# A change to a kernel

A Trainium2 kernel in raw Bass. Each change is traced through the code before it is run; then its result is given, and at the end why.

## The inputs

The reference program's inputs, by name, type and shape:

~~~text
L0_attn_a_x: float32 [4, 1024, 256]
L0_attn_a_W_q: float32 [256, 256]
L0_attn_a_W_k: float32 [256, 256]
L0_attn_a_W_v: float32 [256, 256]
L0_attn_a_W_o: float32 [256, 256]
L0_attn_a_W_down_kv: float32 [256, 64]
L0_attn_a_W_up_k: float32 [64, 256]
L0_attn_a_W_up_v: float32 [64, 256]
L0_attn_b_Wq: float32 [256, 256]
L0_attn_b_Wv: float32 [256, 256]
L0_attn_b_Wg: float32 [256, 256]
L0_attn_b_Wo: float32 [256, 256]
L0_attn_b_beta: float32 [16]
L0_attn_b_ln_gamma: float32 [256]
L0_attn_b_ln_beta: float32 [256]
L0_ffn_gate_w: float32 [256, 8]
L0_ffn_w1: float32 [8, 256, 1024]
L0_ffn_w2: float32 [8, 1024, 256]
L1_attn_a_qkv_w: float32 [768, 256]
L1_attn_a_out_w: float32 [256, 256]
L1_attn_b_Wi: float32 [256, 256]
L1_attn_b_Wf: float32 [256, 256]
L1_attn_b_Wg: float32 [256, 256]
L1_attn_b_conv_i: float32 [256, 4]
L1_attn_b_conv_f: float32 [256, 4]
L1_attn_b_g_norm_weight: float32 [256]
L1_attn_b_Wo: float32 [256, 256]
L1_ffn_U1: float32 [256, 64]
L1_ffn_V1: float32 [64, 1024]
L1_ffn_b1: float32 [1024]
L1_ffn_U2: float32 [1024, 64]
L1_ffn_V2: float32 [64, 256]
L1_ffn_b2: float32 [256]
~~~

## The kernel

This version passes the check below. Parts that the changes do not touch are left out, as marked.

~~~python
import math
import numpy as np
from contextlib import ExitStack
import concourse.bass as bass
from concourse import mybir
F32 = mybir.dt.float32
F32R = mybir.dt.float32r
BF16 = mybir.dt.bfloat16
U32 = mybir.dt.uint32
ALU = mybir.AluOpType
ACT = mybir.ActivationFunctionType
AXX = mybir.AxisListType.X
ds = bass.ds
P = 128
B, T, D = 4, 1024, 256
NT = B * T // P
TB = T // P
DC = D // P
G = 4
# ... lines 20 to 23 left out
START = 4
# ... lines 25 to 33 left out
    def sem(self, name):
        s = self.nc.alloc_semaphore(f"{self.name}_{name}")
        self.sems.append(s)
        self.all_sems.append(s)
        return s
# ... lines 39 to 54 left out
    def __init__(self, ph, X, ident, hT, ps_t, buffers=1):
        self.nc, self.X, self.ident, self.hT, self.ps_t, self.buffers = ph.nc, X, ident, hT, ps_t, buffers
# ... lines 57 to 111 left out
def skewed_turns(eng, turn):
    with eng.Fori(0, B - 1) as b:
        for h in range(2):
            turn(b * 2 + h, h, True, True)
    turn(NG - 2, 0, True, False)
    turn(NG - 1, 1, False, False)
# ... lines 118 to 133 left out
        self.tiles = self.u1, self.v1, v1_top, v1_rest, self.bias1, self.u2, self.v2, self.bias2
# ... lines 135 to 149 left out
        self.tiles = [ph.sb(n, [P, DC, D]) for n in ("wi", "wf", "wg", "wo")]
# ... lines 151 to 158 left out
def low_rank_ffn(nc, ph, X, ident, W, out=None, following=None):
# ... lines 160 to 180 left out
    with nc.Block() as block:
# ... lines 182 to 281 left out
        def _(pe):
# ... lines 283 to 296 left out
            def hidden(g, m):
# ... lines 298 to 303 left out
                for j in range(2):
                    half = slice(j * R, (j + 1) * R)
# ... lines 306 to 355 left out
def retention(nc, ph, X, ident, a, acc, raw):
# ... lines 357 to 362 left out
    S = ph.sb("S", [P, DC, GT])
# ... lines 364 to 374 left out
    sums = Rounded(ph, X, acc, raw)
# ... lines 376 to 389 left out
    with nc.Block() as block:
# ... lines 391 to 397 left out
        def _(pool):
# ... lines 399 to 402 left out
            def turn(g, more):
# ... lines 404 to 409 left out
            with pool.Fori(0, NG - 2) as g:
                turn(g, True)
            for g in (NG - 2, NG - 1):
                turn(g, False)
        @block.vector
        def _(dve):
# ... lines 416 to 435 left out
            def turn(g, h, following, more):
# ... lines 437 to 465 left out
            skewed_turns(dve, turn)
        @block.scalar
        def _(act):
# ... lines 469 to 484 left out
            def turn(g, h, following, more):
# ... lines 486 to 496 left out
            skewed_turns(act, turn)
        @block.tensor
        def _(pe):
# ... lines 500 to 521 left out
            def turn(g, h, following, more):
# ... lines 523 to 561 left out
            skewed_turns(pe, turn)
def gated_recurrence(nc, ph, X, ident, W):
# ... lines 564 to 592 left out
    with nc.Block() as block:
# ... lines 594 to 597 left out
        def _(pool):
# ... lines 599 to 602 left out
            def turn(g, more):
# ... lines 604 to 609 left out
            with pool.Fori(0, NG - 2) as g:
                turn(g, True)
            for g in (NG - 2, NG - 1):
                turn(g, False)
        @block.vector
        def _(dve):
# ... lines 616 to 633 left out
            def turn(g, h, following, more):
# ... lines 635 to 661 left out
            skewed_turns(dve, turn)
        @block.scalar
        def _(act):
# ... lines 665 to 694 left out
            def turn(g, h, following, more):
# ... lines 696 to 713 left out
            skewed_turns(act, turn)
        @block.tensor
        def _(pe):
# ... lines 717 to 733 left out
            def turn(g, h, following, more):
# ... lines 735 to 759 left out
            skewed_turns(pe, turn)
def expert_ffn(nc, ph, X, ident, a, raw, then):
    E, FF = a["L0_ffn_w1"].shape[0], a["L0_ffn_w1"].shape[2]
# ... lines 763 to 796 left out
def route(nc, ph, X, ident, a, E, R, C, KT, h_rows, acc, idxT, gT, raw):
# ... lines 798 to 804 left out
    sc, ex, pr = (ph.sb(n, [P, TB, B, E]) for n in ("sc", "ex", "pr"))
    mx, sm, rc = (ph.sb(n, [P, TB, B]) for n in ("mx", "sm", "rc"))
    PR = [ph.sb(f"PR{i}", [2 * R, TH]) for i in range(2)]
    vals, idx = ph.sb("vals", [2 * R, KT]), ph.sb("idx", [2 * R, KT], U32)
    rowf = ph.sb("rowf", [2 * R, KT])
    both = ph.sb("both", [P, 2, C, 2 * R])
# ... lines 811 to 813 left out
    ps_x = ph.ps("ps_x", [P, TB, B, E])
# ... lines 815 to 822 left out
    x_tr, x_ok, e_ok, p_ok = ph.sem("x_tr"), ph.sem("x_ok"), ph.sem("e_ok"), ph.sem("p_ok")
# ... lines 824 to 826 left out
    with nc.Block() as block:
# ... lines 828 to 855 left out
        def _(dve):
# ... lines 857 to 870 left out
            wide = lambda m: m[:, :, :].rearrange("p j b -> p (j b)").unsqueeze(2).to_broadcast([P, TB * B, E])
            flat = lambda m: m[:, :, :, :].rearrange("p j b e -> p (j b) e")
            dve.wait_ge(x_tr, START + 1)
            nc.vector.tensor_copy(flat(sc), flat(ps_x))
# ... lines 875 to 878 left out
            dve.wait_ge(e_ok, START + 1)
# ... lines 880 to 886 left out
            for r in range(KT // 8):
                now, after, eight = PR[r % 2], PR[(r + 1) % 2], slice(8 * r, 8 * r + 8)
# ... lines 889 to 892 left out
                if r < KT // 8 - 1:
                    nc.vector.match_replace(after[:, :], vals[:, eight], now[:, :], -1.0).then_inc(struck, 1)
# ... lines 895 to 913 left out
        def _(act):
# ... lines 915 to 923 left out
            nc.scalar.activation(ex[:, :, :, :], sc[:, :, :, :], ACT.Exp).then_inc(e_ok, 1)
# ... lines 925 to 927 left out
        def _(pe):
            pe.wait_ge(weights, 48)
            def score(g):
                pe.wait_ge(ln.hTok, START + (g + 1) * DC)
                pe.wait_ge(s_sb, START + g)
                for c in range(DC):
                    i = nc.tensor.matmul(ps_s[0:E, :], gate_w[:, c, :], hT[:, c, ds(g * GT, GT)],
                                         start=(c == 0), stop=(c == DC - 1))
                i.then_inc(s_mm, 1)
            ln.tensor(pe, 0)
            with pe.Fori(0, NG // 2 - 1) as p:
                for s in range(2):
                    ln.tensor(pe, p * 2 + s + 1, 1 - s)
                    score(p * 2 + s)
            ln.tensor(pe, NG - 1, 1)
            score(NG - 2)
            score(NG - 1)
            pe.wait_ge(s_sb, START + NG)
            for b in range(B):
                for j in range(TB):
                    i = nc.tensor.transpose(ps_x[:, j % G * 2 + j // G, b, :], scT[:, (b * TB + j) * P:(b * TB + j + 1) * P],
# ... lines 949 to 966 left out
def experts(nc, ph, ident, E, C, M, h_rows, acc, idxT, gT, raw, then):
# ... lines 968 to 990 left out
    def quarter(s, k):
        if k < 2:
            return [t[:, k, :] for t in (raw.w1, *w1p[s])]
        half = slice((k - 2) * M // 2, (k - 1) * M // 2)
        return [t[:, half, :] for t in (raw.w2, *w2p[s])]
    def expert_turns(eng, turn):
        for s in range(2):
            turn(s, s, s == 0, False)
        with eng.Fori(1, EP - 1) as ep:
            for s in range(2):
                turn(ep * 2 + s, s, False, False)
        for s in range(2):
            turn(E - 2 + s, s, False, s == 1)
    cells = lambda t, e: t[:, :, :].rearrange("p c (b e) -> p b c e", e=E)[:, :, :, ds(e, 1)]
    with nc.Block() as block:
# ... lines 1006 to 1073 left out
        def _(dve):
# ... lines 1075 to 1098 left out
            def turn(e, s, first, last):
# ... lines 1100 to 1110 left out
            expert_turns(dve, turn)
        @block.scalar
        def _(act):
# ... lines 1114 to 1129 left out
            def turn(e, s, first, last):
# ... lines 1131 to 1140 left out
            expert_turns(act, turn)
        @block.tensor
        def _(pe):
# ... lines 1144 to 1151 left out
            def turn(e, s, first, last):
# ... lines 1153 to 1183 left out
            expert_turns(pe, turn)
# ... lines 1185 to 1199 left out
        self.A = ph.sb("sums", [P, NT - 2 * G, D])
# ... lines 1201 to 1250 left out
def attention_decay(nc, ph, X, ident, a):
# ... lines 1252 to 1254 left out
    with ExitStack() as own:
        V = ph.sb("V", [P, B, H, TB, HD + 1])
# ... lines 1257 to 1261 left out
def attention_window(nc, name, X, ident, a, raw, held, late):
    qparts = nc.dram_tensor(f"{name}_qparts", (B * D, PARTS, T), BF16, kind="Internal").ap()
    kparts = nc.dram_tensor(f"{name}_kparts", (B * D, PARTS, TB * KBLK + NGL), BF16, kind="Internal").ap()
    OD = nc.dram_tensor(f"{name}_OD", (2, 2, B * H // 2, HD, GT), F32, kind="Internal").ap()
    OS = nc.dram_tensor(f"{name}_OS", (B * H // 2, 4, GT), F32, kind="Internal").ap()
    with ExitStack() as own:
        V = Phase(nc, own, name).sb("V", [P, B, H, TB, HD + 1])
# ... lines 1269 to 1280 left out
class SplitSets:
# ... lines 1282 to 1312 left out
    def sync(self, sp, g):
        s, b, h = g % 2, g // 2, g % 2
        def cols(k):
            return slice(P if k == 3 and h == 0 else 0, GT - P if k == 1 and h == 1 else GT)
# ... lines 1317 to 1329 left out
def project_latent(nc, ph, X, ident, a, parts, V):
# ... lines 1331 to 1349 left out
    consts, wl_mm, table_ok = ph.sem("consts"), ph.sem("wl_mm"), ph.sem("table_ok")
# ... lines 1351 to 1358 left out
    with nc.Block() as block:
# ... lines 1360 to 1388 left out
        def _(dve):
# ... lines 1390 to 1398 left out
            dve.wait_ge(table_ok, START + 2)
# ... lines 1400 to 1415 left out
        def _(act):
            ln.scalar(act, 0, 0)
            act.wait_ge(tabled, 32)
            for n, table in enumerate((falls, grows)):
                nc.scalar.mul(table[:, :], table[:, :], D ** 0.25 * math.exp(0.01 * (T // 2 - n))).then_inc(table_ok, 1)
# ... lines 1421 to 1479 left out
class SplitBlocks:
# ... lines 1481 to 1531 left out
    def sync(self, sp, g):
        s, b, h = g % 2, g // 2, g % 2
        def out(t, n, lo, tile, w):
            rows = t[b * D:(b + 1) * D, n, lo:lo + w].rearrange("(h c i) t -> c h i t", c=DC, i=HD // 2)
# ... lines 1536 to 1546 left out
def project_rotary(nc, ph, X, ident, raw, qparts, kparts, V):
# ... lines 1548 to 1562 left out
    with nc.Block() as block:
# ... lines 1564 to 1585 left out
        def _(dve):
# ... lines 1587 to 1590 left out
            def products(g, s):
                h, u = g % 2, 2 * g + s
                now = slice(h * GT, (h + 1) * GT)
# ... lines 1594 to 1611 left out
                total(g, 0)
                products(g, 1)
                if g < NG - 2:
                    ln.vector_rows(dve, g + 2)
                total(g, 1)
            split.vector(dve, NG - 1)
        @block.scalar
        def _(act):
            act.wait_ge(raw.next_in, loaded)
            for odd in range(2):
                nc.scalar.copy(wp[:, :, :, odd, :],
                               w[:, :, 0:2 * D].rearrange("p c (s n two) -> p c s n two", s=2, two=2)[:, :, :, :, odd]
                               ).then_inc(wp_ok, 1)
            ln.scalar(act, 0, 0)
            act.wait_ge(sin_in, 64)
            nc.scalar.mul(sin[:, 0, :], sin[:, 0, :], -1.0).then_inc(sin_ok, 1)
            for g in range(NG):
                b, h = g // 2, g % 2
                if g < NG - 1:
                    ln.scalar(act, g + 1, 1 - h)
                if g:
                    split.scalar_second(act, g - 1)
                for k in range(G // 2):
                    act.wait_ge(v_mm, START + g * (G // 2) + k + 1)
                    for j in range(2):
                        nc.scalar.copy(V[:, b, :, h * G + 2 * k + j, 0:HD],
                                       ps_v[:, j, :].rearrange("p (h d) -> p h d", h=H)).then_inc(v_ok, 1)
                split.scalar_first(act, g)
            split.scalar_second(act, NG - 1)
        @block.tensor
        def _(pe):
            keep_dense(nc, ident, ps_q[1][:, 0, :], 5)
            ln.tensor(pe, 0)
            pe.wait_ge(wp_ok, START + 2)
            for g in range(NG):
                h = g % 2
                pe.wait_ge(ln.hTok, START + (g + 1) * DC)
                for s in range(2):
                    pe.wait_ge(ab_ok, START + 2 * (g - 1) + s + 1)
                    for c in range(DC):
                        for k in range(DC):
                            i = nc.tensor.matmul(ps_q[s][:, c, :], wp[:, k, s, c, :], hT[:, h, k, :],
                                                 start=(k == 0), stop=(k == DC - 1))
                    i.then_inc(q_mm, 1)
                    if s == 0 and g < NG - 1:
                        ln.tensor(pe, g + 1)
                for k in range(G // 2):
                    pe.wait_ge(v_ok, START + g * G + 2 * k)
                    for j in range(2):
                        t = (2 * k + j) * P
                        for c in range(DC):
                            i = nc.tensor.matmul(ps_v[:, j, :], hT[:, h, c, t:t + P], w[:, c, 2 * D:3 * D],
                                                 start=(c == 0), stop=(c == DC - 1))
                    i.then_inc(v_mm, 1)
def heads_decay(nc, ph, ident, a, parts, V, OD):
    NP = B * H // 2
    U = 2 * TB
    AHEAD = U + 14
    TURN = AHEAD - U - 2
    NPB, NSD, NX = 12, 3, 3
    plus = [[ph.sb(f"plus_{n}{i}", [P, T], F32R) for n in "qk"] for i in range(4)]
    minus = [[ph.sb(f"minus_{n}{i}", [P, T], F32R) for n in "qk"] for i in range(2)]
    ones = ph.sb("ones", [2, T])
    table = ph.sb("table", [P, 2 * T - P])
    seen = ph.sb("seen", [P, P])
    SD = [ph.sb(f"SD{i}", [P, T]) for i in range(NSD)]
    DG = [ph.sb(f"DG{i}", [P, U, P]) for i in range(3)]
    mx = [ph.sb(f"mx{i}", [P, U]) for i in range(3)]
    NM = ph.sb("NM", [U, P])
    NMp = [[ph.sb(f"NM_{n}{i}", [U, P], F32R) for n in ("top", "rest")] for i in range(2)]
    PM = [ph.sb(f"PM{i}", [P, GT]) for i in range(NPB)]
    OE = [ph.sb(f"OE{i}", [P, GT]) for i in range(2)]
    ps_s = [ph.ps(f"ps_s{i}", [P, 2, GT]) for i in range(2)]
    ps_x = [ph.ps(f"ps_x{i}", [P, GT]) for i in range(NX)]
    ps_v = ph.ps("ps_v", [P, GT])
    tabled, oned = ph.dma_sem("tabled"), ph.dma_sem("oned")
    plus_in = [ph.dma_sem(f"plus_in{i}") for i in range(4)]
    minus_in = [ph.dma_sem(f"minus_in{i}") for i in range(2)]
    rows_in = [ph.dma_sem(f"rows_in{i}") for i in range(2)]
    out_to = [ph.dma_sem(f"out_to{i}") for i in range(2)]
# ... lines 1692 to 1705 stand in the diff
    ROWS = 8 * 16
    with nc.Block() as block:
        @block.sync
        def _(sp):
            ph.start(sp)
            def load(p, which, tiles, done):
                qs, ks = (slice(0, T - P), slice(P, T)) if which else (slice(0, T), slice(0, T))
                n = T - P if which else T
                for r in range(2):
                    rows = slice((2 * p + r) * HD, (2 * p + r + 1) * HD)
                    q, k = (t[:, :].bitcast(F32) for t in tiles)
                    z = r * 64
                    sp.dma_start(q[z:z + 2 * HD, qs], parts[which, rows, :, qs].rearrange("d n t -> (d n) t")
                                 ).then_inc(done, 16)
                    sp.dma_start(q[z + 2 * HD:z + 3 * HD, qs], parts[which, rows, 0, qs]).then_inc(done, 16)
                    sp.dma_start(k[z:z + 2 * HD, ks], parts[2 + which, rows, 0:1, ks].to_broadcast([HD, 2, n])
                                 ).then_inc(done, 16)
                    sp.dma_start(k[z + 2 * HD:z + 3 * HD, ks], parts[2 + which, rows, 1, ks]).then_inc(done, 16)
            def maxima(p):
                sp.wait_ge(nr_ok, START + p + 1)
                for r in range(2):
                    for n in range(2):
                        for q in (plus[p % 4][0], minus[p % 2][0]):
                            z = r * 64 + SROW + n
                            sp.dma_start(q[z:z + 1, :].bitcast(F32).rearrange("a (t q) -> a t q", t=TB),
                                         NMp[p % 2][n][r * TB:(r + 1) * TB, :].bitcast(F32)).then_inc(rows_in[p % 2], 16)
            def store(p):
                sp.wait_ge(ov_ok, START + p + 1)
                for j in range(4):
                    sp.dma_start(OD[j // 2, j % 2, p, :, :], OE[p % 2][j * 32:j * 32 + HD, :]
                                 ).then_inc(out_to[p % 2], 16)
                sp.dma_start(OS[p, :, :], OE[p % 2][HD:P:32, :]
                             ).then_inc(out_to[p % 2], 16)
            load(0, 0, plus[0], plus_in[0])
            load(1, 0, plus[1], plus_in[1])
            load(0, 1, minus[0], minus_in[0])
            load(2, 0, plus[2], plus_in[2])
            maxima(0)
            for p in range(NP):
                if p >= 1:
                    sp.wait_ge(x_mm, START + use_of(p * U - 1, 1) + 1)
                if p + 3 < NP:
                    load(p + 3, 0, plus[(p + 3) % 4], plus_in[(p + 3) % 4])
                if p + 1 < NP:
                    load(p + 1, 1, minus[(p + 1) % 2], minus_in[(p + 1) % 2])
                if p >= 1:
                    store(p - 1)
                if p + 1 < NP:
                    maxima(p + 1)
            store(NP - 1)
            for s in range(2):
                sp.wait_ge(out_to[s], 5 * 16 * (NP // 2))
        @block.gpsimd
        def _(pool):
            nc.gpsimd.memset(ones[:, :], 1.0).then_inc(ones_ok, 1)
            def rest_of(p):
                pool.wait_ge(e_ok, START + turn_use(p) + 1)
                nc.gpsimd.tensor_tensor(NMp[p % 2][1][:, :], NM[:, :], NMp[p % 2][0][:, :].bitcast(F32),
                                        ALU.subtract).then_inc(nr_ok, 1)
            for i in range(N):
                p, t, r = i // U, i % U // 2, 1 - i % 2
                pool.wait_ge(m_ok, START + i + 1)
                nc.gpsimd.tensor_tensor(DG[p % 3][:, r * TB + t, :], SD[i % NSD][:, t * P:(t + 1) * P],
                                        mx[p % 3][:, r * TB + t:r * TB + t + 1].to_broadcast([P, P]),
                                        ALU.subtract).then_inc(dg_ok, 1)
                if i % U == 3 and p:
                    rest_of(p - 1)
            rest_of(NP - 1)
        @block.vector
        def _(dve):
            nc.vector.memset(ps_v[:, :], 0.0).then_inc(zero_ok, 1)
            nc.vector.memset(table[:, 0:T - P], 1.0)
            dve.wait_ge(table_ok, START + 1)
            nc.vector.scalar_tensor_tensor(table[:, T - P:T], seen[:, :], 1.0, table[:, T - P:T],
                                           ALU.add, ALU.max)
            dve.drain()
            for i in range(N):
                p, t, r = i // U, i % U // 2, 1 - i % 2
                dve.wait_ge(s_mm, START + i + 1)
                if i >= NSD:
                    dve.wait_ge(dg_ok, START + i + 1 - NSD)
                nc.vector.tensor_tensor_reduce(SD[i % NSD][:, :],
                                               ps_s[i % 2][:, :, :].rearrange("p a n -> p (a n)"),
                                               table[:, (TB - 1 - t) * P:(TB - 1 - t) * P + T], 1.0, -3e38,
                                               ALU.mult, ALU.max, accum_out=mx[p % 3][:, r * TB + t:r * TB + t + 1]
                                               ).then_inc(m_ok, 1)
        @block.scalar
        def _(act):
            def negated(p):
                u = turn_use(p)
                act.wait_ge(x_mm, START + u + 1)
                if p >= 2:
                    act.wait_ge(rows_in[p % 2], ROWS * (p // 2))
                if p:
                    act.wait_ge(nr_ok, START + p)
# ... lines 1801 to 1809 stand in the diff
            def collect(p):
                act.wait_ge(pv_mm, START + (p + 1) * TB)
                if p >= 2:
                    act.wait_ge(out_to[p % 2], 5 * 16 * (p // 2))
                nc.scalar.copy(OE[p % 2][:, :], ps_v[:, :]).then_inc(ov_ok, 1)
            act.dma_start(table[:, T - P:], a["decay"][:, T - P:]).then_inc(tabled, 16)
            act.dma_start(seen[:, :], a["masks"][:, 0:P]).then_inc(tabled, 16)
            act.wait_ge(tabled, 32)
            nc.scalar.activation(table[:, T - P:], table[:, T - P:], ACT.Square, scale=D ** 0.5).then_inc(table_ok, 1)
            act.wait_ge(ones_ok, START + 1)
            for _, k in plus + minus:
                for r in range(2):
                    act.dma_start(k[r * 64 + SROW:r * 64 + MROW, :].bitcast(F32), ones[:, :]).then_inc(oned, 16)
            negated(0)
            for i in range(N):
                if (i + TURN) % U == 0 and (i + TURN) // U < NP:
                    negated((i + TURN) // U)
                exps(i)
                if i % U == 1 and i >= U:
                    collect(i // U - 1)
            collect(NP - 1)
        @block.tensor
        def _(pe):
            def score(i, half):
                p, t, r = i // U, i % U // 2, 1 - i % 2
                q, k = plus[p % 4]
                if half == 0:
                    if i % U == 0:
                        pe.wait_ge(plus_in[p % 4], LOADS * (p // 4 + 1))
                    if i >= 2:
                        pe.wait_ge(m_ok, START + i - 1)
                x = nc.tensor.matmul(ps_s[i % 2][:, half, :], q[at(r), t * P:(t + 1) * P],
                                     k[at(r), half * GT:(half + 1) * GT], start=True, stop=True)
                if half == 1:
                    x.then_inc(s_mm, 1)
            def turned(p):
                u = turn_use(p)
                pe.wait_ge(m_ok, START + (p + 1) * U)
# ... lines 1848 to 1857 stand in the diff
                    pe.wait_ge(e_ok, START + u + 1 - NX)
                bank = ps_x[u % NX]
                cut = min(max(t - half * G, 0), G) * P
                after = min(max(t + 1 - half * G, 0), G) * P
                for (q, k), lo, hi in ((minus[p % 2], 0, cut), (plus[p % 4], after, GT)):
# ... lines 1863 to 1882 stand in the diff
                                             PM[w % NPB][:, :], start=(t == 0), stop=(t == TB - 1),
                                             tile_position=(0, j * 32))
                x.then_inc(pv_mm, 1)
            keep_dense(nc, ident, ps_x[NX - 1][:, :], 10)
            for i in range(AHEAD):
                for half in range(2):
                    score(i, half)
                nc.tensor.matmul(ps_x[NX - 1][:, 0:2 * P], ident[:, :],
                                 ident[:, :].unsqueeze(1).to_broadcast([P, 2, P]), start=True, stop=True)
                if i == U + 2:
                    turned(0)
            pe.wait_ge(oned, 16 * 12)
            pe.wait_ge(zero_ok, START + 1)
            for i in range(N):
# ... lines 1897 to 1911 stand in the diff
def heads_window(nc, ph, ident, a, qparts, kparts, V, out):
    OD, OS = out
    NP = B * H // 2
    U = 2 * TB
    AHEAD = 2 * U + U // 2
    NST, NS, NX = 5, 3, 4
    WS = 2 * KBLK
    LATE = 2
    Q = [ph.sb(f"Q{i}", [P, 2, T], BF16) for i in range(NST)]
    KX = TB * KBLK
    KW = KX + NGL
    K = [ph.sb(f"K{i}", [P, 2, KX + 32], BF16) for i in range(NST)]
    table = ph.sb("table", [P, 2, WS])
    near = ph.sb("near", [P, P])
    signs = ph.sb("signs", [P, 3, P])
    hide = ph.sb("hide", [P, 2, GT], BF16)
    same = ph.sb("same", [P, P], BF16)
    SD = [ph.sb(f"SD{i}", [P, WS]) for i in range(NS)]
    mx = [ph.sb(f"mx{i}", [P, U]) for i in range(3)]
    NM, NR = ph.sb("NM", [U, P]), ph.sb("NR", [U, P])
    NMp = [[ph.sb(f"NM_{n}{i}", [U, P], BF16) for n in range(PARTS)] for i in range(2)]
    PM = [ph.sb(f"PM{i}", [P, U // 2, GT]) for i in range(2)]
    PG = [ph.sb(f"PG{i}", [P, GT]) for i in range(2)]
    VG = ph.sb("VG", [P, NP, P])
    OE = [ph.sb(f"OE{i}", [P, GT]) for i in range(2)]
    ps_s = [ph.ps(f"ps_s{i}", [P, GT]) for i in range(NS)]
    ps_x = [ph.ps(f"ps_x{i}", [P, GT]) for i in range(NX)]
    ps_v = ph.ps("ps_v", [P, GT])
    tabled, globals_in = ph.dma_sem("tabled"), ph.dma_sem("globals_in")
    st_in = [ph.dma_sem(f"st_in{i}") for i in range(NST)]
    rows_in = [ph.dma_sem(f"rows_in{i}") for i in range(2)]
    out_to = [ph.dma_sem(f"out_to{i}") for i in range(2)]
    ones_ok, clear_ok = ph.sem("ones_ok"), ph.sem("clear_ok")
    sign_ok, sign_mm, hide_ok = ph.sem("sign_ok"), ph.sem("sign_mm"), ph.sem("hide_ok")
    s_mm, m_ok, x_mm, e_ok = ph.sem("s_mm"), ph.sem("m_ok"), ph.sem("x_mm"), ph.sem("e_ok")
    nr_ok, pv_mm, ov_ok = ph.sem("nr_ok"), ph.sem("pv_mm"), ph.sem("ov_ok")
    N = NP * U
    MAXIMA, GLOBALS = 7, 4
    def use_of(p, k):
        return LATE + 10 * p - max(p - (NP - LATE), 0) + k - (k > MAXIMA and p >= NP - LATE)
    def score_use(p, r, block):
        return use_of(p, (0, 2, 5, 8)[block] + r)
    def global_use(p):
        return use_of(p, GLOBALS)
    def turn_use(p):
        return use_of(p - LATE, MAXIMA) if p >= LATE else p
    def last_use(p):
        return score_use(p, 1, 3)
    LOADS = 9 * 16
    ROWS = 2 * PARTS * 16
    with nc.Block() as block:
        @block.sync
        def _(sp):
            ph.start(sp)
            def load(p):
                s = p % NST
                q, k, done = Q[s], K[s], st_in[s]
                rows = slice(2 * p * HD, 2 * (p + 1) * HD)
                both = lambda t: t.rearrange("(r d) t -> d r t", r=2)
                sp.dma_start(q[0:3 * HD, :, :], qparts[rows, :, :].rearrange("(r d) n t -> (d n) r t", r=2)
                             ).then_inc(done, 16)
                sp.dma_start(q[5 * HD:6 * HD, :, :], both(qparts[rows, 0, :])).then_inc(done, 16)
                sp.dma_start(k[5 * HD:6 * HD, :, 0:KW], both(kparts[rows, 2, :])).then_inc(done, 16)
                for r in range(2):
                    one = slice((2 * p + r) * HD, (2 * p + r + 1) * HD)
                    sp.dma_start(k[0:3 * HD, r, 0:KW], kparts[one, 0:1, :].to_broadcast([HD, 3, KW])
                                 ).then_inc(done, 16)
                    sp.dma_start(q[3 * HD:5 * HD, r, :], qparts[one, 0:2, :]).then_inc(done, 16)
                    sp.dma_start(k[3 * HD:5 * HD, r, 0:KW], kparts[one, 1:2, :].to_broadcast([HD, 2, KW])
                                 ).then_inc(done, 16)
            def store(p):
                sp.wait_ge(ov_ok, START + p + 1)
                for j in range(4):
                    sp.dma_start(OD[j // 2, j % 2, p, :, :], OE[p % 2][j * 32:j * 32 + HD, :]
                                 ).then_inc(out_to[p % 2], 16)
                sp.dma_start(OS[p, :, :], OE[p % 2][HD:P:32, :]).then_inc(out_to[p % 2], 16)
            for p in range(NST):
                load(p)
            sp.wait_ge(clear_ok, START + 3 + NST)
            for half in range(2):
# ... lines 1992 to 1996 left out
            for p in range(NP):
                if p + NST < NP:
                    sp.wait_ge(x_mm, START + last_use(p) + 1)
# ... lines 2000 to 2006 left out
        def _(pool):
# ... lines 2008 to 2015 left out
            def maxima(p):
                pool.wait_ge(e_ok, START + turn_use(p) + 1)
                top, mid, low = NMp[p % 2]
                nc.gpsimd.tensor_tensor(NR[:, :], NM[:, :], top[:, :], ALU.subtract).then_inc(nr_ok, 1)
                pool.wait_ge(nr_ok, START + 3 * p + 1)
                nc.gpsimd.tensor_copy(mid[:, :], NR[:, :]).then_inc(nr_ok, 1)
                pool.wait_ge(nr_ok, START + 3 * p + 2)
                nc.gpsimd.tensor_tensor(low[:, :], NR[:, :], mid[:, :], ALU.subtract).then_inc(nr_ok, 1)
                pool.wait_ge(nr_ok, START + 3 * p + 3)
                for n in range(PARTS):
                    for r in range(2):
                        pool.dma_start(Q[p % NST][96 + n:97 + n, r, :].rearrange("a (t q) -> a t q", t=TB),
                                       NMp[p % 2][n][r * TB:(r + 1) * TB, :]).then_inc(rows_in[p % 2], 16)
# ... lines 2029 to 2031 left out
        def _(dve):
# ... lines 2033 to 2036 left out
            for i in range(N):
                p, t, r = i // U, i % U // 2, 1 - i % 2
                n = WS if t else P
                mask = near[:, :] if t == 0 else table[:, 1 if t >= 2 else 0, :]
                dve.wait_ge(s_mm, START + i + 1)
                nc.vector.tensor_tensor_reduce(SD[i % NS][:, 0:n], ps_s[i % NS][:, 0:n], mask, 1.0, -3e38,
                                               ALU.add, ALU.max,
                                               accum_out=mx[p % 3][:, r * TB + t:r * TB + t + 1]).then_inc(m_ok, 1)
        @block.scalar
        def _(act):
            masks = a["masks"].rearrange("p (m k) -> p m k", m=3)
            act.dma_start(near[:, :], masks[:, 0, 0:P]).then_inc(tabled, 16)
# ... lines 2049 to 2052 left out
            def negated(p):
                u = turn_use(p)
                act.wait_ge(x_mm, START + u + 1)
                if p >= 2:
                    act.wait_ge(rows_in[p % 2], ROWS * (p // 2))
                if p:
                    act.wait_ge(nr_ok, START + 3 * p)
                nc.scalar.activation(NMp[p % 2][0][:, :], ps_x[u % NX][0:U, 0:P], ACT.Copy, scale=-1.0)
                nc.scalar.activation(NM[:, :], ps_x[u % NX][0:U, 0:P], ACT.Copy, scale=-1.0).then_inc(e_ok, 1)
            def exps(p, r, blk):
                u = score_use(p, r, blk)
                n = GT if blk < 3 else GT - P
                act.wait_ge(x_mm, START + u + 1)
                if p >= 2:
                    act.wait_ge(pv_mm, START + p - 1)
                nc.scalar.activation(PM[p % 2][:, 2 * blk + r, 0:n], ps_x[u % NX][:, 0:n], ACT.Exp, scale=HD ** -0.5
                                     ).then_inc(e_ok, 1)
            def global_exps(p):
                u = global_use(p)
                act.wait_ge(x_mm, START + u + 1)
                nc.scalar.activation(PG[p % 2][:, 2 * P:], ps_x[u % NX][:, 2 * P:], ACT.Exp, scale=HD ** -0.5)
                nc.scalar.activation(PG[p % 2][64:P, 0:2 * P], ps_x[u % NX][64:P, 0:2 * P], ACT.Exp, scale=HD ** -0.5
                                     ).then_inc(e_ok, 1)
# ... lines 2076 to 2081 left out
            nc.scalar.activation(signs[:, 0, :], near[:, :], ACT.Copy, scale=1.0 / 3e38)
# ... lines 2083 to 2086 left out
            for n, order in enumerate(((0, 1, 0, 2), (0, 2, 0, 2))):
                for k, m in enumerate(order):
                    x = nc.scalar.activation(hide[:, n, k * P:(k + 1) * P], ps_x[NX - 1][:, m * P:(m + 1) * P],
# ... lines 2090 to 2107 left out
        def _(pe):
            def score(i):
                p, t, r = i // U, i % U // 2, 1 - i % 2
                q, k = Q[p % NST], K[p % NST]
                if i % U == 0:
                    pe.wait_ge(st_in[p % NST], LOADS * (p // NST + 1))
                if i >= NS:
                    pe.wait_ge(m_ok, START + i + 1 - NS)
                if t:
                    x = nc.tensor.matmul(ps_s[i % NS][:, 0:WS], q[0:96, r, t * P:(t + 1) * P],
                                         k[0:96, r, (t - 1) * KBLK:(t + 1) * KBLK], start=True, stop=True)
                else:
                    x = nc.tensor.matmul(ps_s[i % NS][:, 0:P], q[0:96, r, 0:P], k[0:96, r, NGL:KBLK],
                                         start=True, stop=True)
                x.then_inc(s_mm, 1)
            def bank_free(u):
                if u >= NX:
                    pe.wait_ge(e_ok, START + u + 1 - NX)
            def turned(p):
# ... lines 2127 to 2129 left out
                nc.tensor.transpose(ps_x[u % NX][0:U, 0:P], mx[p % 3][:, :], ident[:, :]).then_inc(x_mm, 1)
            def hidden(p, r, blk):
                u = score_use(p, r, blk)
                bank_free(u)
                nc.tensor.matmul(ps_x[u % NX][:, :], same[:, :], hide[:, min(blk, 1), :], start=True, stop=False)
            def shifted(p, r, blk, n):
                t = 2 * blk + n
                q, k = Q[p % NST], K[p % NST]
                bank = ps_x[score_use(p, r, blk) % NX]
                w = min(2, TB - t) * P
                x = nc.tensor.matmul(bank[:, 2 * n * P:2 * n * P + w],
                                     k[0:99, r, t * KBLK + NGL:(t + 1) * KBLK], q[0:99, r, t * P:t * P + w],
                                     start=False, stop=(n == 1))
                if n == 1:
                    x.then_inc(x_mm, 1)
            def global_scores(p):
# ... lines 2146 to 2148 left out
                for half in range(2):
                    lo = 0 if half else 2 * P
                    for r in range(2):
                        at = (2 * half + r) * 32
                        x = nc.tensor.matmul(ps_x[u % NX][at:at + 32, lo:], k[0:99, r, KX:KX + 32],
                                             q[0:99, r, half * GT + lo:(half + 1) * GT], start=True, stop=True,
                                             tile_position=(0, at))
                x.then_inc(x_mm, 1)
            def global_values(p):
                if p == 0:
                    pe.wait_ge(globals_in, 16 * 4)
                pe.wait_ge(e_ok, START + last_use(p) + 1)
                pe.wait_ge(ov_ok, START + p)
                nc.tensor.matmul(ps_v[:, :], VG[:, p, :], PG[p % 2][:, :], start=True, stop=False)
            def values(p, t):
                n = t % 2 * 2 * P
                for half in range(2):
                    lo, hi = max(t * P, half * GT), min((t + 2) * P, (half + 1) * GT)
                    if lo < hi:
                        for r in range(2):
                            j, head = 2 * r + half, 2 * p + r
                            x = nc.tensor.matmul(ps_v[j * 32:j * 32 + HD + 1, lo - half * GT:hi - half * GT],
                                                 V[:, head // H, head % H, t, :],
                                                 PM[p % 2][:, t // 2 * 2 + r, n + lo - t * P:n + hi - t * P],
                                                 start=False, stop=(t == (3 if half == 0 else 7)),
                                                 tile_position=(0, j * 32))
                if t == TB - 1:
                    x.then_inc(pv_mm, 1)
            pe.wait_ge(sign_ok, START + 1)
            for m in range(3):
                x = nc.tensor.transpose(ps_x[NX - 1][:, m * P:(m + 1) * P], signs[:, m, :], ident[:, :])
            x.then_inc(sign_mm, 1)
            for i in range(AHEAD):
                score(i)
# ... lines 2183 to 2187 left out
            for p in range(NP):
                pe.wait_ge(rows_in[p % 2], ROWS * (p // 2 + 1))
                for j in range(U):
# ... lines 2191 to 2193 left out
                    if p * U + j + AHEAD < N:
                        score(p * U + j + AHEAD)
                    shifted(p, r, blk, n)
# ... lines 2197 to 2210 left out
def project_heads(nc, ph, X, ident, w, OD, following=None):
# ... lines 2212 to 2214 left out
    sums, rc = ph.sb("sums", [P, GT]), ph.sb("rc", [P, GT])
# ... lines 2216 to 2319 left out
        ident = top.sb("ident", [P, P])
# ... lines 2321 to 2382 left out
~~~

## The check

Each version is built for the chip and then run in the instruction-level simulator with its race detector on. The run must end, and the outputs must be finite and agree with the reference within bounds. A version can fail by a data race, a semaphore race, a deadlock, NaN or inf, wrong values, a read of memory that it has not written, or a refusal by the build. The simulator fills memory that was never written with NaN and refuses most reads of bytes that still belong to an earlier tile.

## Change 1, to the kernel above

~~~diff
--- before.py
+++ after.py
@@ -1692,14 +1692,16 @@
     ones_ok, zero_ok = ph.sem("ones_ok"), ph.sem("zero_ok")
     s_mm, m_ok, dg_ok = ph.sem("s_mm"), ph.sem("m_ok"), ph.sem("dg_ok")
     x_mm, e_ok, pv_mm, ov_ok = ph.sem("x_mm"), ph.sem("e_ok"), ph.sem("pv_mm"), ph.sem("ov_ok")
-    nr_ok, table_ok = ph.sem("nr_ok"), ph.sem("table_ok")
+    nr_ok, table_ok, near_mm = ph.sem("nr_ok"), ph.sem("table_ok"), ph.sem("near_mm")
     N = NP * U
     OD, OS = OD
     at = lambda r: slice(r * 64, r * 64 + SROW)
     with_m = lambda r: slice(r * 64, r * 64 + MROW)
-    def use_of(i, half):
+    def use_of(i, turn):
         turns = min((i + TURN) // U + 1, NP)
-        return 2 * i + half + turns
+        return 2 * i + turn + turns
+    def turn_of(t, half):
+        return half ^ (t // G)
     def turn_use(p):
         return 2 * max(p * U - TURN, 0) + p if p else 0
     LOADS = 4 * 2 * 16
@@ -1801,9 +1803,9 @@
                 nc.scalar.activation(NMp[p % 2][0][:, :], ps_x[u % NX][0:U, 0:P], ACT.Copy, scale=-1.0)
                 nc.scalar.activation(NM[:, :], ps_x[u % NX][0:U, 0:P], ACT.Copy, scale=-1.0).then_inc(e_ok, 1)
             def exps(i):
-                for half in range(2):
-                    u, n = use_of(i, half), 2 * i + half
-                    act.wait_ge(x_mm, START + u + 1)
+                act.wait_ge(x_mm, START + use_of(i, 1) + 1)
+                for turn in range(2):
+                    u, n = use_of(i, turn), 2 * i + turn
                     if n >= NPB:
                         act.wait_ge(pv_mm, START + (n - NPB) // 4 + 1)
                     nc.scalar.activation(PM[n % NPB][:, :], ps_x[u % NX][:, :], ACT.Exp).then_inc(e_ok, 1)
@@ -1848,10 +1850,10 @@
                 if u >= NX:
                     pe.wait_ge(e_ok, START + u + 1 - NX)
                 nc.tensor.transpose(ps_x[u % NX][0:U, 0:P], mx[p % 3][:, :], ident[:, :]).then_inc(x_mm, 1)
-            def shifted(i, half):
+            def shifted(i, turn):
                 p, t, r = i // U, i % U // 2, i % 2
-                u = use_of(i, half)
-                if half == 0 and i % U == 0:
+                u, half = use_of(i, turn), turn_of(t, turn)
+                if turn == 0 and i % U == 0:
                     pe.wait_ge(minus_in[p % 2], LOADS * (p // 2 + 1))
                     pe.wait_ge(rows_in[p % 2], ROWS * (p // 2 + 1))
                 if u >= NX:
@@ -1863,20 +1865,23 @@
                     if lo < hi:
                         x = nc.tensor.matmul(bank[:, lo:hi], k[with_m(r), t * P:(t + 1) * P],
                                              q[with_m(r), half * GT + lo:half * GT + hi], start=True, stop=True)
-                if cut == after:
+                if turn == 1:
                     x.then_inc(x_mm, 1)
-            def diagonal(i):
+            def diagonal(i, z):
                 p, t, r = i // U, i % U // 2, i % 2
-                u = use_of(i, t // G)
+                u = use_of(i, 0)
+                at_z = slice(z, z + P // 2)
+                lo = t % G * P + z
                 pe.wait_ge(dg_ok, START + p * U + 2 * t + 2 - r)
-                nc.tensor.transpose(ps_x[u % NX][:, t % G * P:(t % G + 1) * P], DG[p % 3][:, r * TB + t, :],
-                                    ident[:, :]).then_inc(x_mm, 1)
+                return nc.tensor.transpose(ps_x[u % NX][:, lo:lo + P // 2], DG[p % 3][at_z, r * TB + t, :],
+                                           ident[at_z, at_z])
             def values(p, t):
                 for r in range(2):
                     n = 2 * p + r
                     for half in range(2):
-                        j, w = 2 * r + half, 4 * (p * TB + t) + 2 * r + half
-                        pe.wait_ge(e_ok, START + use_of(2 * (p * TB + t) + r, half) + 1)
+                        j, turn = 2 * r + half, turn_of(t, half)
+                        w = 4 * (p * TB + t) + 2 * r + turn
+                        pe.wait_ge(e_ok, START + use_of(2 * (p * TB + t) + r, turn) + 1)
                         if t == 0:
                             pe.wait_ge(ov_ok, START + p)
                         x = nc.tensor.matmul(ps_v[j * 32:j * 32 + HD + 1, :], V[:, n // H, n % H, t, :],
@@ -1897,15 +1902,16 @@
                 ahead = i + AHEAD
                 if (i + TURN) % U == 0 and (i + TURN) // U < NP:
                     turned((i + TURN) // U)
-                diag = i % U // 2 // G
-                for half in range(2):
-                    if ahead < N:
-                        score(ahead, half)
-                    shifted(i, half)
-                    if half == diag and diag == 0:
-                        diagonal(i)
-                if diag == 1:
-                    diagonal(i)
+                near, far = i % 2 * 64, (1 - i % 2) * 64
+                if ahead < N:
+                    score(ahead, 0)
+                shifted(i, 0)
+                diagonal(i, near).then_inc(near_mm, 1)
+                if ahead < N:
+                    score(ahead, 1)
+                shifted(i, 1)
+                pe.wait_ge(near_mm, START + i + 1)
+                diagonal(i, far).then_inc(x_mm, 1)
                 if i % 2 == 1 and i >= 3:
                     values((i - 3) // U, (i - 3) % U // 2)
             values(NP - 1, TB - 1)
~~~

### Trace

1. The hunks, in order.
   - Semaphores: `near_mm` is added through `ph.sem`. `use_of(i, half)` becomes `use_of(i, turn)` with the same arithmetic, and `turn_of(t, half) = half ^ (t // G)` is new.
   - ScalarE `exps`: one wait on `x_mm` for turn 1, then two activations into `PM[(2*i + turn) % NPB]`.
   - TensorE `shifted`: takes a turn and derives the half; `x_mm` is raised when `turn == 1`.
   - TensorE `diagonal`: transposes 64 rows of `DG` into 64 columns of the bank of turn 0, and returns the instruction.
   - `values`: the PM slot and the `e_ok` wait follow the turn.
   - Main loop: score 0, shifted 0, near diagonal, score 1, shifted 1, wait on `near_mm`, far diagonal.

2. Which half does each turn hold? `turn_of` is an XOR with 0 or 1, hence its own inverse.
   - For t = 0..3, turn 0 is half 0. For t = 4..7, turn 0 is half 1. In both cases turn 0 is the half with the diagonal block.
   - Turn 0, t = 3: `cut = 384`, `after = 512`. The first piece covers 0..384, the second is empty, and columns 384..512 remain.
   - Turn 0, t = 4 with half 1: `cut = 0`, `after = 128`; columns 0..128 remain.
   - Turn 1, t = 3 with half 1: `cut = after = 0`, and one matmul fills 0..512. Turn 1, t = 4 with half 0: `cut = after = 512`, again one matmul.
   - So `x` exists whenever `turn == 1` reaches `x.then_inc(x_mm, 1)`.

3. Do the two transposes fill the 128 remaining columns correctly? `lo = t % G * P + z`, with z = 0 and 64 in some order. The input `DG[at_z, ...]` is [64, 128], the identity slice [64, 64], and the output [128, 64]. The Trainium skill (TensorE, PE-mode transpose) gives `out = in.T @ identity`. Rows z..z+63 therefore land in columns z..z+63, and the pair equals the old full transpose. `ident[64:128, 64:128]` is itself an identity block and starts at the same partition as the data. Output columns start on fp32 boundaries within one 2 KiB bank. Starts 0 and 64 are legal row-tile positions, the ones `with_m(r)` already gives.

4. Does `x_mm` still number the uses? TURN is 30 - 16 - 2 = 12.
   - i = 0: `turns = 1`, uses 1 and 2, after `turned(0)` as use 0. Two increments follow, from `shifted(0, 1)` and then the far diagonal. The count goes START + 1, + 2, + 3, and `exps(0)` waits for START + 2 + 1.
   - i = 4: `turned(1)` is use 2*4 + 1 = 9. `use_of(4, 0)` is 8 + 2 = 10 and turn 1 is 11. Iteration 3 ends at use 6 + 1 + 1 = 8, so the total before is 9; the turn makes 10, and iteration 4 ends at 12.
   - Last trip: `turns` is capped at NP, and each iteration still adds two.

   The near diagonal adds to `near_mm` only, and shifted turn 0 adds nothing. The first of an iteration's two increments does not mean that use 0 is ready, but `exps` waits for both. The sync wait on `use_of(p * U - 1, 1) + 1` and the wait in `negated` also sit at iteration or turn boundaries.

5. Could two row tiles write one PSUM bank together? The PSUM page says that row tiles of TensorE writing one bank must be kept apart by software.
   - For i = 0, shifted uses partitions from 0, and `near = 0`; this is the same row group in bank 1. For i = 1, shifted starts at 64 and `near = 64`. Again they match.
   - The far transpose uses the other row group and the same bank as shifted turn 0 and near. `pe.wait_ge(near_mm, START + i + 1)` precedes it. The increment is attached to the near transpose itself, so it marks completion, and the TensorE page says MATMULs end in program order, which covers shifted turn 0.
   - Beside far may run `shifted(i, 1)`, whose bank is one use later, and `score(ahead, 1)`, which writes `ps_s`. AHEAD is 30, so score uses row group `1 - i % 2`, in another bank from every `ps_x` write.
   - i = 1: uses 3 and 4, banks 0 and 1. `shifted(1, 1)` goes to bank 1, held by use 1; it waits for `e_ok` START + 2, which follows the activation of use 1, hence far of i = 0.

   No pair on one bank stays unordered.

6. May ScalarE read a bank while TensorE writes it? Reads of uses u0 and u1 of i begin after both increments, hence after far. The next write to either bank is three uses later and waits on `e_ok`. Turns in between shift the numbers equally: at i = 4, use 10 waits for use 7, which is `use_of(3, 0)`. This closes.

7. Does the later single `x_mm` wait make a cycle? `shifted(i, 1)` needs at most exps of i - 1, which needs only far of i - 1, issued earlier. `shifted(4, 1)`, use 11, needs use 8, again of i = 3. `values` at odd i reads i - 3 and i - 2, already issued. `exps(8)`, n = 16, needs `pv_mm` START + 2, raised by the values issued at i = 5. `collect(0)` follows `exps(17)` and needs the eighth values call, issued at i = 17; `values(1, 0)` at i = 19 then waits for `ov_ok` START + 1. No cycle.

8. Does the earlier `dg_ok` wait block a needed score? For i = 0 near needs START + 2, the pool's first two subtractions, behind `m_ok` START + 2. Those scores belong to the preload of 30. In general the wait needs scores up to i + 1, while those through i + 29 are complete pairs. The half-issued score i + 30 is not needed. The pool's `rest_of(p - 1)` needs a turn issued well earlier. The wait formula matches the pool's swapped r: r = 0 is produced second, giving pU + 2t + 2.

9. Are `DG` and `PM` slots safe? `DG[p % 3]` is rewritten for p + 3, after a DVE result of a score. For index 48, that score is issued at i = 18, after all diagonals of p = 0 (i ≤ 15), and TensorE ends in order. For `PM`, `exps` writes n = 2i + turn. `values` reads w = 4(pTB + t) + 2r + turn, equal to n for i = 2(pTB + t) + r. At t = 5, half 0 reads turn 1 and waits for its `e_ok`; half 1 reads turn 0. Operands and waits agree.

10. `near_mm` has one incrementer and one waiter, both TensorE, raised once per i and waited at START + i + 1. It is made like the other `ph.sem` semaphores; how they are brought to START and how many the whole kernel allocates stand in omitted lines. `diag` is used nowhere afterwards.

11. Accumulation flags: each `ps_x` write of shifted has `start=True, stop=True`, and the transposes overwrite. Clearing bits touches no data, and nothing in `ps_x` accumulates, so the extra transpose loses nothing.

12. No fault is found. The riskiest new access is the far transpose into the bank that the other row tile has just written; `pe.wait_ge(near_mm, START + i + 1)` closes it. Remaining risk lies in omitted semaphore setup and a builder rule on the 64-row transposes. The forecast is a pass.

Verdict before the run: it passes the check (chance of passing: 86 in 100).

### Result

The version passed the check. It also gave the right result on a Trainium2 chip.

## Why change 1 passed

A near version failed with a data race:

~~~text
PsumBankConflict: PSUM bank conflict (core 0): PE WRITE(s0Ah_ps_x1) and the earlier PE WRITE(s0Ah_ps_x1) both use PSUM bank 5, partitions 0-31, and nothing orders them: the earlier instruction is PE instruction #280 and engine PE is only synchronized with PE instructions through #273. PSUM collision: two Tensor Engine matmuls from different row tiles (stationary operands at SBUF partitions 0 and 64, tiling mode 64x128) write the same PSUM bank quadrant (partitions 0-127 and 0-127) without ordering. The PE array runs different row tiles of one tiling mode concurrently; on trn2 this is NRT error 1004 (PSUM_COLLISION) at 4 or more fp32 columns per matmul and silently wrong sums at 1-2 columns.
[cut]
~~~

From that version to this one:

~~~diff
--- before.py
+++ after.py
@@ -1693,5 +1693,5 @@
     s_mm, m_ok, dg_ok = ph.sem("s_mm"), ph.sem("m_ok"), ph.sem("dg_ok")
     x_mm, e_ok, pv_mm, ov_ok = ph.sem("x_mm"), ph.sem("e_ok"), ph.sem("pv_mm"), ph.sem("ov_ok")
-    nr_ok, table_ok = ph.sem("nr_ok"), ph.sem("table_ok")
+    nr_ok, table_ok, near_mm = ph.sem("nr_ok"), ph.sem("table_ok"), ph.sem("near_mm")
     N = NP * U
     OD, OS = OD
@@ -1907,8 +1907,9 @@
                     score(ahead, 0)
                 shifted(i, 0)
-                diagonal(i, near)
+                diagonal(i, near).then_inc(near_mm, 1)
                 if ahead < N:
                     score(ahead, 1)
                 shifted(i, 1)
+                pe.wait_ge(near_mm, START + i + 1)
                 diagonal(i, far).then_inc(x_mm, 1)
                 if i % 2 == 1 and i >= 3:
~~~

The weakest place is the far transpose. Each diagonal block is now made by two 64-row transposes, and both write the `ps_x` bank of turn 0. `shifted(i, 0)` and the near transpose share a row group (`i % 2 * 64`). `diagonal(i, far)` reads stationary data from the other row group and writes the same bank.

The rule is in the Trainium skill's PSUM page and in the message: different row tiles of one tiling mode must not write one bank quadrant at the same time, and software must order them. Matmuls ending in program order does not stop them from overlapping.

`pe.wait_ge(near_mm, START + i + 1)` supplies that order. Its increment sits on the near transpose, so it marks completion, and the earlier `shifted(i, 0)` matmuls have then ended too.

The near version lacked exactly this semaphore, increment and wait. Its message reports two PE writes to `ps_x1`, from partitions 0 and 64 in tiling mode 64x128, with PE instruction #280 unordered because PE was synchronized only through #273. The later one is likely a far transpose, and the earlier one a near transpose or a `shifted` matmul; the message does not say which. The original kernel used one 128-row transpose with `ident[:, :]`, so it had no second 64-row tile in the bank.

The trace in hindsight. The forecast was right. Step 5 decided it: it found the two row groups in one bank and closed the pair with the `near_mm` wait.

Step 7 is false in "which needs only far of i - 1": `exps` also waits on `pv_mm` once `n >= NPB`, that is from i = 6, where n = 12. The same step then checks such a wait for `exps(8)`, so its finding stands.

Step 10 rested on omitted lines for bringing the semaphores to START and for the semaphore total. The pass settles that doubt for the run, as it does the doubt in step 12 about a builder rule on the 64-row transposes.

To carry over. When one TensorE transpose is split into row tiles that write the same PSUM bank, find a wait or an explicit drain that covers the completion of the last write from the other row tile before each switch; program order alone does not separate them.
